# A change to a kernel

A Trainium2 kernel in raw Bass. Each change is traced through the code before it is run; then its result is given, and at the end why.

## The inputs

From the reference program:

~~~python
kernel_name = 'mk_gnn_resnorm_d4_gnn_r64_9f25eb'
~~~

The reference program's inputs, by name, type and shape:

~~~text
x: float32 [50000, 256]
src: int32 [25000]
dst: int32 [25000]
edge_type_16: int32 [25000]
edge_weight: float32 [25000]
L0_gnn_W_l: float32 [256, 256]
L0_gnn_b_l: float32 [256]
L0_gnn_W_r: float32 [256, 256]
L1_gnn_W1: float32 [16, 64, 4, 4]
L1_gnn_root1: float32 [256, 256]
L1_gnn_bias1: float32 [256]
L1_gnn_W2: float32 [16, 64, 4, 4]
L1_gnn_root2: float32 [256, 256]
L1_gnn_bias2: float32 [256]
L2_gnn_W: float32 [256, 256]
L2_gnn_b: float32 [256]
L3_gnn_W1: float32 [256, 256]
L3_gnn_b1: float32 [256]
L3_gnn_W2: float32 [256, 256]
L3_gnn_att_src: float32 [256]
L3_gnn_att_dst: float32 [256]
L3_gnn_b2: float32 [256]
~~~

## The kernel

This version passes the check below. Parts that the changes do not touch are left out, as marked.

~~~python
from contextlib import ExitStack
import concourse.bass as bass
from concourse import mybir
F32 = mybir.dt.float32
BF16 = mybir.dt.bfloat16
I32 = mybir.dt.int32
ALU = mybir.AluOpType
ACT = mybir.ActivationFunctionType
AX = mybir.AxisListType
P = 128
SLOTS = 4
BSLOTS = 4
R = 6
# ... lines 14 to 17 left out
class Counter:
    def __init__(self, sem):
        self.sem = sem
        self.base = 0
    def at(self, n):
        return n + self.base
    def close(self, steps):
        self.base += steps
def gnn_kernel(nc, A, out):
    x_in = A["x"]
    N, D = x_in.shape
    E = A["src"].shape[0]
    T = -(-E // P)
    EP = P * T
    FULLP = E // T
    RESTE = E - FULLP * T
    assert D == 256 and T % SLOTS == 0 and N < 256 * 256
    ITERS = T // SLOTS
    AUX = 4
    DW = D + AUX
    HEAD = N + 1
    AGGR = -(-(HEAD + P) // P) * P
    BATCH = P * R
    NBATCH = N // BATCH
    REST = N - NBATCH * BATCH
    assert 0 < REST <= P
    NT = NBATCH * R + 1
    C2 = D // P
    ctx = ExitStack()
    with ctx:
        def sb(name, shape, dt=F32, stack=ctx):
            return stack.enter_context(nc.sbuf_tensor(name, shape, dt))
        def counter(name):
# ... lines 51 to 57 stand in the diff
        agg_s = dram("agg_s", [AGGR, D])
        x1 = dram("x1", [N, D])
        y1 = dram("y1", [N, D])
        x2 = dram("x2", [N, D])
        x3 = dram("x3", [N, DW])
        y3 = dram("y3", [N, D])
        att = dram("att", [N, 2])
        ident = sb("ident", [P, P])
        identb = sb("identb", [P, P], BF16)
        lower = sb("lower", [P, P])
        lowerb = sb("lowerb", [P, P], BF16)
        upper = sb("upper", [P, P])
        ones = sb("ones", [P, P])
        onesb = sb("onesb", [P, P], BF16)
        iota = sb("iota", [P, D], BF16)
        rel_iota = sb("rel_iota", [P, 96], BF16)
        part = sb("part", [P, 1])
        zero_b = sb("zero_b", [P, D], BF16)
        mats = {n: sb("w_" + n, [P, C2, D]) for n in ("wl", "wr", "root1", "root2", "l2", "g1", "g2")}
        rel_w = [sb(f"rel_w{i}", [96, 1024], BF16) for i in range(2)]
        bias3 = {n: sb("b_" + n, [3, D], BF16) for n in ("bl", "bias1", "bias2", "b2")}
# ... lines 79 to 88 left out
        for o, s in ((ed, "d"), (es, "s")):
            o.same = sb("same_" + s, [P, T])
            o.gather = sb("gather_" + s, [P, T], I32)
            o.scatter = sb("scatter_" + s, [P, T], I32)
            o.head = sb("head_" + s, [P, 1], I32)
# ... lines 94 to 100 left out
        ed.dst = sb("dst_idx", [P, T], I32)
# ... lines 102 to 104 left out
        load = [counter(f"load{i}") for i in range(4)]
        put_head = counter("put_head")
        stored = [counter(f"stored{i}") for i in range(BSLOTS)]
        idx_ready = [counter(f"idx_ready{k}") for k in range(SLOTS)]
        gathered = [counter(f"gathered{k}") for k in range(SLOTS)]
        scattered = [counter(f"scattered{k}") for k in range(SLOTS)]
        msg_ready = [counter(f"msg_ready{k}") for k in range(SLOTS)]
        acc_ready = [counter(f"acc_ready{k}") for k in range(SLOTS)]
        row_ready = [counter(f"row_ready{k}") for k in range(SLOTS)]
        relw_ready = [counter(f"relw_ready{k}") for k in range(SLOTS)]
        prod_ready = [counter(f"prod_ready{k}") for k in range(SLOTS)]
        turned = [counter(f"turned{k}") for k in range(SLOTS)]
        turned_sb = [counter(f"turned_sb{k}") for k in range(SLOTS)]
        product = [counter(f"product{k}") for k in range(SLOTS)]
# ... lines 119 to 125 left out
        chain = counter("chain")
        pe_step = counter("pe_step")
        act_step = counter("act_step")
        pool_step = counter("pool_step")
        ready = counter("ready")
        cleared = counter("cleared")
        own_step = counter("own_step")
        deviation = counter("deviation")
        def link(eng, ins):
            chain.close(1)
            ins.then_inc(chain.sem, 1)
            eng.wait_ge(chain.sem, chain.base)
        with ExitStack() as tmp:
# ... lines 139 to 149 left out
            tp = tmp.enter_context(nc.psum_tensor("tp", [P, 4, 512], F32))
# ... lines 151 to 155 left out
            block = tmp.enter_context(nc.Block())
            @block.sync
            def _(sp):
                loads = 0
                for i, n in enumerate(("L0_gnn_W_l", "L0_gnn_W_r")):
                    sp.dma_start(w_raw[:, i], A[n].rearrange("(c p) n -> p c n", p=P)).then_inc(load[0].sem, 16)
                    loads += 1
                for n, src in plain.items():
                    sp.dma_start(mats[n][:, :, :], A[src].rearrange("(c p) n -> p c n", p=P)).then_inc(load[0].sem, 16)
                    loads += 1
                for i, n in enumerate(("L3_gnn_att_src", "L3_gnn_att_dst")):
                    for c in range(C2):
                        sp.dma_start(att_col[:, i, c:c + 1], A[n][c * P:(c + 1) * P].rearrange("(p a) -> p a", a=1)).then_inc(load[0].sem, 16)
                        loads += 1
                sp.dma_start(b_l2[:, :], A["L2_gnn_b"].rearrange("(a d) -> a d", a=1).broadcast_to([P, D])).then_inc(load[0].sem, 16)
                sp.dma_start(b_g1[:, :], A["L3_gnn_b1"].rearrange("(a d) -> a d", a=1).broadcast_to([P, D])).then_inc(load[0].sem, 16)
                loads += 2
                for i in range(4):
                    for k in range(3):
                        sp.dma_start(b_raw[k:k + 1, i, :], b_dram[i].rearrange("(a d) -> a d", a=1)).then_inc(load[0].sem, 16)
                        loads += 1
                sp.wait_ge(pool_step.sem, 1)
                for i, n in enumerate(("L1_gnn_W1", "L1_gnn_W2")):
                    for k in range(3):
                        for j in range(4):
                            sp.dma_start(rel_raw[32 * k:32 * k + RELS, i, j * D:(j + 1) * D].rearrange("r (b o) -> r b o", o=4),
                                         A[n].rearrange("r b i o -> i r b o")[j]).then_inc(load[1].sem, 16)
# ... lines 183 to 185 left out
            def _(pool):
                pool.memset(rel_raw[:, :, :], 0.0).then_inc(pool_step.sem, 1)
                pool.memset(ones[:, :], 1.0)
                pool.memset(onesb[:, :], 1.0)
                pool.memset(eps_col[:, 0:1], EPS / 4)
                pool.memset(eps_col[:, 1:2], EPS)
                pool.memset(zero_b[:, :], 0.0)
                pool.iota(iota[:, :], [[1, D]], base=0, channel_multiplier=0, allow_small_or_imprecise_dtypes=True)
                pool.iota(rel_iota[:, :], [[0, 3], [1, 32]], base=0, channel_multiplier=0, allow_small_or_imprecise_dtypes=True)
                pool.iota(part[:, :], [[0, 1]], base=0, channel_multiplier=1, allow_small_or_imprecise_dtypes=True).then_inc(pool_step.sem, 1)
                pool.wait_ge(pool_step.sem, 2)
                pool.affine_select(ident[:, :], ones[:, :], [[-1, P]], ALU.is_equal, 0.0, base=0, channel_multiplier=1)
                pool.affine_select(identb[:, :], onesb[:, :], [[-1, P]], ALU.is_equal, 0.0, base=0, channel_multiplier=1)
                pool.affine_select(lower[:, :], ones[:, :], [[1, P]], ALU.is_gt, 0.0, base=0, channel_multiplier=-1)
                pool.affine_select(lowerb[:, :], onesb[:, :], [[1, P]], ALU.is_gt, 0.0, base=0, channel_multiplier=-1)
                pool.affine_select(upper[:, :], ones[:, :], [[-1, P]], ALU.is_gt, 0.0, base=0, channel_multiplier=1).then_inc(pool_step.sem, 1)
            pool_step.close(3)
            @block.vector
            def _(dve):
                dve.wait_ge(pool_step.sem, 3)
# ... lines 206 to 208 left out
                for k in range(2):
                    link(dve, dve.tensor_tensor(sel[:, 3 + k:4 + k], sel[:, 3 + k:4 + k], sel[:, 4 + k:5 + k], ALU.subtract))
                dve.wait_ge(load[0].sem, load[0].base)
                link(dve, dve.tensor_scalar(w_raw[:, :, :, :], w_raw[:, :, :, :], 0.5, None, ALU.mult))
                link(dve, dve.tensor_scalar(b_raw[:, 0, :], b_raw[:, 0, :], 0.5, None, ALU.mult))
                for i in range(2):
                    for c in range(C2):
                        link(dve, dve.tensor_scalar(att_bc[:, i, c, :], ones[:, :], att_col[:, i, c:c + 1], None, ALU.mult))
                ready.close(1)
                dve.nop().then_inc(ready.sem, 1)
                link(dve, dve.tensor_copy(b_part[:, 0], b_raw[:, :, :]))
                link(dve, dve.tensor_tensor(b_raw[:, :, :], b_raw[:, :, :], b_part[:, 0], ALU.subtract))
                link(dve, dve.tensor_copy(b_part[:, 1], b_raw[:, :, :]))
                link(dve, dve.tensor_tensor(b_raw[:, :, :], b_raw[:, :, :], b_part[:, 1], ALU.subtract))
                link(dve, dve.tensor_copy(b_part[:, 2], b_raw[:, :, :]))
                for i, n in enumerate(names):
# ... lines 225 to 228 left out
                dve.wait_ge(load[1].sem, load[1].base)
                link(dve, dve.tensor_copy(rel_hi[:, :, :], rel_raw[:, :, :]))
                link(dve, dve.tensor_tensor(rel_raw[:, :, :], rel_raw[:, :, :], rel_hi[:, :, :], ALU.subtract))
                link(dve, dve.tensor_copy(rel_mid[:, :, :], rel_raw[:, :, :]))
                link(dve, dve.tensor_tensor(rel_raw[:, :, :], rel_raw[:, :, :], rel_mid[:, :, :], ALU.subtract))
# ... lines 234 to 239 left out
                for i, o in enumerate((mats["wl"], mats["wr"], w2t)):
                    dve.wait_ge(pe_step.sem, 1 + i)
                    for c in range(C2):
                        link(dve, dve.tensor_copy(o[:, c, :], tp[:, c, 0:D]))
                dve.wait_ge(pe_step.sem, 4)
                link(dve, dve.tensor_copy(va[:, :], bc[:, 0, 0:D]))
                link(dve, dve.tensor_copy(vb[:, :], bc[:, 1, 0:D]))
            @block.tensor
            def _(pe):
                pe.wait_ge(ready.sem, ready.base)
                done = chain.base - 2 - 6
                srcs = (lambda j, c: w_raw[:, 0, j, c * P:(c + 1) * P],
                        lambda j, c: w_raw[:, 1, j, c * P:(c + 1) * P],
                        lambda j, c: mats["g2"][:, j, c * P:(c + 1) * P])
                for i, s in enumerate(srcs):
                    if i:
                        pe.wait_ge(chain.sem, done + 2 * i)
                    for j in range(C2):
                        for c in range(C2):
                            ins = pe.transpose(tp[:, c, j * P:(j + 1) * P], s(j, c), ident[:, :])
                    ins.then_inc(pe_step.sem, 1)
                pe.wait_ge(chain.sem, done + 6)
                for i in range(2):
                    for c in range(C2):
# ... lines 264 to 383 stand in the diff
            def _(act):
                for c in primed:
                    act.sem_inc(c.sem, 1)
                    c.close(1)
# ... lines 388 to 411 stand in the diff
                prv = sb("prv_" + name, [P, T, 4], F32, tmp)
                rec = sb("cur_" + name, [P, T, 4], F32, tmp)
                nxt = sb("nxt_" + name, [P, T, 4], F32, tmp)
                diag = sb("diag_" + name, [P, 2, P], F32, tmp)
                f1 = sb("f1_" + name, [P, T], F32, tmp)
                f2 = sb("f2_" + name, [P, T], F32, tmp)
                samen = sb("samen_" + name, [P, T], F32, tmp)
                end = sb("end_" + name, [P, T], F32, tmp)
                inhead = sb("inhead_" + name, [P, T], F32, tmp)
                intail = sb("intail_" + name, [P, T], F32, tmp)
                back = sb("back_" + name, [P, P], F32, tmp)
                sameC = sb("sameC_" + name, [P, C, T], F32, tmp)
                samenC = sb("samenC_" + name, [P, C, T], F32, tmp)
                V = sb("V_" + name, [P, C, T], F32, tmp)
                fwd = sb("fwd_" + name, [P, C * T], F32, tmp)
                bwd = sb("bwd_" + name, [P, C * T], F32, tmp)
                runs = sb("runs_" + name, [P, 2, C], F32, tmp)
                ph = tmp.enter_context(nc.psum_tensor("ph_" + name, [P, 2, 512], F32))
                pc = tmp.enter_context(nc.psum_tensor("pc_" + name, [P, 2, 512], F32))
                marks = {}
                block = tmp.enter_context(nc.Block())
                @block.sync
                def _(sp):
                    for t_, r0 in ((prv, 0), (rec, 1), (nxt, 2)):
                        sp.dma_start(t_[:, :, :].rearrange("p t f -> p (t f)"),
                                     src_dram[r0:r0 + EP, :].rearrange("(p t) f -> p (t f)", p=P)).then_inc(load[0].sem, 16)
                load[0].close(48)
                @block.vector
                def _(dve):
                    dve.wait_ge(load[0].sem, load[0].base)
                    key, first, last = rec[:, :, 0], rec[:, 0, 0:1], rec[:, T - 1, 0:1]
                    link(dve, dve.tensor_tensor(o.same[:, :], key, prv[:, :, 0], ALU.is_equal))
                    link(dve, dve.memset(o.same[:, 0:1], 0.0))
                    link(dve, dve.tensor_tensor(samen[:, :], key, nxt[:, :, 0], ALU.is_equal))
                    link(dve, dve.tensor_scalar(end[:, :], samen[:, :], -1.0, 1.0, ALU.mult, ALU.add))
                    link(dve, dve.memset(samen[:, T - 1:T], 0.0))
                    link(dve, dve.tensor_scalar(inhead[:, :], key, first, None, ALU.is_equal))
                    link(dve, dve.tensor_scalar(intail[:, :], key, last, None, ALU.is_equal))
                    link(dve, dve.tensor_copy(o.gather[:, :], rec[:, :, 1]))
                    link(dve, dve.tensor_scalar(f1[:, :], part[:, :].broadcast_to([P, T]), float(HEAD), None, ALU.add))
                    link(dve, dve.tensor_tensor(f1[:, :], f1[:, :], key, ALU.subtract))
                    link(dve, dve.tensor_tensor(f1[:, :], f1[:, :], inhead[:, :], ALU.mult))
                    link(dve, dve.tensor_tensor(f1[:, :], f1[:, :], key, ALU.add))
                    link(dve, dve.tensor_scalar(f2[:, :], end[:, :], -FAR, FAR, ALU.mult, ALU.add))
                    link(dve, dve.tensor_tensor(o.scatter[:, :], f1[:, :], f2[:, :], ALU.add))
                    link(dve, dve.tensor_tensor(f1[:, 0:1], first, nxt[:, T - 1, 0:1], ALU.is_equal))
# ... lines 458 to 460 left out
                    marks["diag"] = chain.base
                    dve.wait_ge(pe_step.sem, pe_step.at(1))
                    link(dve, dve.scalar_tensor_tensor(o.carry[:, :], ph[:, 0, 0:P], last, lower[:, :], ALU.is_equal, ALU.mult))
                    link(dve, dve.scalar_tensor_tensor(back[:, :], ph[:, 1, 0:P], first, upper[:, :], ALU.is_equal, ALU.mult))
# ... lines 465 to 478 left out
                    dve.wait_ge(pe_step.sem, pe_step.at(2))
# ... lines 480 to 501 left out
                def _(pe):
                    pe.wait_ge(chain.sem, marks["diag"])
                    pe.matmul(ph[:, 0, 0:P], ones[:, :], diag[:, 0, :], start=True, stop=True)
                    pe.matmul(ph[:, 1, 0:P], ones[:, :], diag[:, 1, :], start=True, stop=True).then_inc(pe_step.sem, 1)
                    pe.wait_ge(chain.sem, marks["runs"])
                    pe.matmul(pc[:, 0, 0:C], o.carry[:, :], runs[:, 0, :], start=True, stop=True)
                    pe.matmul(pc[:, 1, 0:C], back[:, :], runs[:, 1, :], start=True, stop=True).then_inc(pe_step.sem, 1)
# ... lines 509 to 530 left out
        def edge_pass(name, o, table, tw, agg, aw, weight, matrix=None, bias=None, rel=None, with_aux=False):
            n_pe = 3 if matrix is not None else 1
            GATHER_LEAD = SLOTS + 2 if matrix is not None else SLOTS
            with ExitStack() as tmp:
# ... lines 535 to 540 left out
                ps = tmp.enter_context(nc.psum_tensor("ps_" + name, [P, 8, 512], F32))
# ... lines 542 to 550 left out
                marks = {}
                block = tmp.enter_context(nc.Block())
                @block.gpsimd
                def _(pool):
                    def gather(i, k):
                        pool.wait_ge(idx_ready[k].sem, idx_ready[k].at(i + 1))
                        pool.nop(nofuse=True)
                        pool.indirect_dma_start(
                            out=rows[:, k, :], out_offset=None, in_=table[:, :],
                            in_offset=bass.IndirectOffsetOnAxis(ap=gidx[:, k:k + 1], axis=0),
                            bounds_check=N - 1, oob_is_err=False).then_inc(gathered[k].sem, 16)
                    def scatter(i, k):
                        pool.wait_ge(res_ready[k].sem, res_ready[k].at(i + 1))
                        pool.nop(nofuse=True)
                        pool.indirect_dma_start(
                            out=agg[:, :], out_offset=bass.IndirectOffsetOnAxis(ap=sidx[:, k:k + 1], axis=0),
                            in_=res[:, k, :], in_offset=None,
                            bounds_check=HEAD + P - 1, oob_is_err=False).then_inc(scattered[k].sem, 16)
                    all_tiles(pool, (GATHER_LEAD, gather), (0, scatter))
                    pool.wait_ge(ready.sem, ready.at(1))
                    pool.indirect_dma_start(
                        out=agg[:, :], out_offset=bass.IndirectOffsetOnAxis(ap=o.head[:, 0:1], axis=0),
                        in_=headrow[:, :], in_offset=None, bounds_check=N - 1, oob_is_err=False).then_inc(put_head.sem, 16)
                    pool.wait_ge(put_head.sem, put_head.at(16))
                @block.sync
                def _(sp):
                    for k in range(SLOTS):
                        sp.wait_ge(scattered[k].sem, scattered[k].at(16 * ITERS))
                    sp.dma_start(headrow[:, :], agg[HEAD:HEAD + P, :]).then_inc(load[0].sem, 16)
                @block.scalar
                def _(act):
                    def weigh(i, k):
                        act.wait_ge(gathered[k].sem, gathered[k].at(i * 16 + 16))
                        act.wait_ge(msg_used[k].sem, msg_used[k].at(i))
                        w = rows[:, k, D:D + 1] if weight is None else weight[:, bass.ds(i * SLOTS + k, 1)]
                        act.activation(msg[:, k, :], rows[:, k, 0:D], ACT.Copy, scale=w).then_inc(msg_ready[k].sem, 1)
                    def next_index(i, k):
                        act.wait_ge(msg_ready[k].sem, msg_ready[k].at(i))
                        act.copy(gidx[:, k:k + 1], o.gather[:, bass.ds(i * SLOTS + k, 1)]).then_inc(idx_ready[k].sem, 1)
                    def turn_out(i, k):
                        act.wait_ge(turned[k].sem, turned[k].at(i + 1))
                        act.wait_ge(*before_slot(product, k, i))
                        act.copy(accT[:, k % 2, :], turn_ps[:, k % 2, :]).then_inc(turned_sb[k].sem, 1)
                    if matrix is None:
                        all_tiles(act, (0, weigh), (SLOTS, next_index))
                    else:
                        all_tiles(act, (3, weigh), (SLOTS + 3, next_index), (0, turn_out))
                        act.wait_ge(pe_step.sem, pe_step.at(2))
                        act.copy(accT[:, 0, :], turn_ps[:, 0, :]).then_inc(act_step.sem, 1)
                @block.vector
                def _(dve):
                    link(dve, dve.memset(acc[:, :, :], 0.0))
                    def multiply(i, k):
# ... lines 604 to 606 left out
                        for h in range(2):
                            ins = dve.tensor_tensor(
# ... lines 609 to 613 left out
                    def add(i, k):
# ... lines 615 to 627 left out
                        ins = dve.scalar_tensor_tensor(acc[:, k, 0:D], acc[:, (k - 1) % SLOTS, 0:D], o.same[:, t], new, ALU.mult, ALU.add)
                        if with_aux:
                            ins = dve.scalar_tensor_tensor(acc[:, k, D:aw], acc[:, (k - 1) % SLOTS, D:aw], o.same[:, t],
                                                           aux[:, t, :].rearrange("p a f -> p (a f)"), ALU.mult, ALU.add)
                        ins.then_inc(acc_ready[k].sem, 1)
                    def finish(i, k):
# ... lines 634 to 638 left out
                        if bias is not None:
                            ins = dve.tensor_tensor(res[:, k, 0:D], out_ps[:, k % 2, :], bias[:, :], ALU.add)
                        else:
                            ins = dve.tensor_copy(res[:, k, 0:D], out_ps[:, k % 2, :])
# ... lines 643 to 662 left out
                def _(pe):
                    def turn(i, k):
                        pe.wait_ge(*before_slot(turned_sb, k, i))
                        pe.wait_ge(acc_ready[k].sem, acc_ready[k].at(i + 1))
                        for c in range(C2):
                            ins = pe.transpose(turn_ps[:, k % 2, c * P:(c + 1) * P], acc[:, k, c * P:(c + 1) * P], ident[:, :])
                        ins.then_inc(turned[k].sem, 1)
                    def multiply(i, k):
                        pe.wait_ge(*before_slot(row_ready, k, i))
                        pe.wait_ge(turned_sb[k].sem, turned_sb[k].at(i + 1))
                        for c in range(C2):
                            ins = pe.matmul(out_ps[:, k % 2, :], accT[:, k % 2, c * P:(c + 1) * P], matrix[:, c, :],
                                            start=(c == 0), stop=(c == C2 - 1))
                        ins.then_inc(product[k].sem, 1)
                    def spread(i, k):
                        pe.wait_ge(*before_slot(prod_ready, k, i))
                        for h in range(2):
                            ins = pe.matmul(rel_ps[:, 2 * (k % 2) + h, :], rel_hot[:, bass.ds((i * SLOTS + k) * P, P)],
                                            rel[:, h * 512:(h + 1) * 512], start=True, stop=True)
                        ins.then_inc(relw_ready[k].sem, 1)
                    def block_sum(i, k):
                        pe.wait_ge(*before_slot(acc_ready, k, i))
                        pe.wait_ge(prod_ready[k].sem, prod_ready[k].at(i + 1))
                        for j in range(4):
                            ins = pe.matmul(out_ps[:, k % 2, :], ident[:, :], prod[:, k % 2, j * D:(j + 1) * D], start=(j == 0), stop=(j == 3))
# ... lines 688 to 696 left out
                    if matrix is not None:
                        pe.wait_ge(turned_sb[SLOTS - 2].sem, turned_sb[SLOTS - 2].at(ITERS))
                        pe.wait_ge(chain.sem, marks["carried"])
                        for c in range(C2):
                            ins = pe.transpose(ps[:, 0, c * P:(c + 1) * P], carried[:, c * P:(c + 1) * P], ident[:, :])
# ... lines 702 to 704 left out
                        for c in range(C2):
                            ins = pe.matmul(ps[:, 3, 0:D], accT[:, 0, c * P:(c + 1) * P], matrix[:, c, :], start=(c == 0), stop=(c == C2 - 1))
# ... lines 707 to 748 left out
        def node_pass(name, ins, target, kind, matrix=None, bias=None):
# ... lines 750 to 754 left out
            with ExitStack() as tmp:
# ... lines 756 to 763 left out
                junk = sb(f"junk_{name}", [P, 2, R, 2, D], BF16, tmp) if kind == "gcn" else None
                xT = sb(f"xT_{name}", [P, 2, PAIRS, 512], F32, tmp)
                ps = tmp.enter_context(nc.psum_tensor("ps_" + name, [P, 8, 512], F32))
                turn_ps, out_ps = ps[:, 0:PAIRS, :], ps[:, PAIRS:2 * PAIRS, :]
                eps = eps_col[:, 0:1] if kind == "sage" else eps_col[:, 1:2]
                block = tmp.enter_context(nc.Block())
# ... lines 770 to 776 left out
                def _(sp):
                    def fetch(i, s, n, pp, r):
                        sp.wait_ge(batch_done[s].sem, batch_done[s].at(i))
                        sp.nop(nofuse=True)
                        for j, (a, w) in enumerate(ins):
                            sp.dma_start(inp[s][j][0:pp, 0:r, :].rearrange("p r d -> p (r d)"), view(a, n, pp, r)).then_inc(load[s].sem, 16)
                    batches(sp, (0, fetch))
                if matrix is not None:
                    @block.tensor
                    def _(pe):
# ... lines 787 to 812 left out
                def _(act):
# ... lines 814 to 856 left out
                def _(dve):
                    def join(i, s, n, pp, r):
# ... lines 859 to 865 left out
                        for g, m in pairs(r):
                            for q in range(2 * g, 2 * g + m):
                                w = dinv[0:pp, bass.ds(n * R + q, 1)] if kind == "gcn" else own[0:pp, s, q:q + 1]
                                last = dve.scalar_tensor_tensor(own_in[0:pp, q, 0:D], own_in[0:pp, q, 0:D], w, ag[0:pp, q, 0:D], ALU.mult, ALU.add)
                            last.then_inc(pre_ready[g].sem, 1)
                    def combine(i, s, n, pp, r):
# ... lines 872 to 880 left out
                        for g, m in pairs(r):
# ... lines 882 to 887 left out
                            if kind == "gcn":
                                for q in range(a, b):
                                    last = dve.scalar_tensor_tensor(us[0:pp, q, :], o_ps[:, q - a, :], dinv[0:pp, bass.ds(n * R + q, 1)],
# ... lines 891 to 903 left out
                        for g, m in pairs(r):
# ... lines 905 to 907 left out
                            for q in range(2 * g, 2 * g + m):
# ... lines 909 to 911 left out
                                for j, v in ((0, va), (1, vb)):
                                    last = dve.scalar_tensor_tensor(junk[0:pp, s % 2, q, j, :], us[0:pp, q, :], 0.0, v[0:pp, :], ALU.max, ALU.mult,
                                                                    accum_out=attb[0:pp, s, q, j:j + 1])
# ... lines 915 to 965 left out
        def one_hot_relations():
            with ExitStack() as tmp:
                hot = sb("hot_rel", [P, SLOTS, 96], BF16, tmp)
                ps = tmp.enter_context(nc.psum_tensor("ps_rel", [P, SLOTS, 1024], BF16))
                block = tmp.enter_context(nc.Block())
                @block.vector
                def _(dve):
                    with dve.Fori(0, ITERS) as i:
                        for k in range(SLOTS):
                            dve.wait_ge(turned[k].sem, turned[k].at(i))
                            dve.tensor_scalar(hot[:, k, :], rel_iota[:, :], ed.rel[:, bass.ds(i * SLOTS + k, 1)], None, ALU.is_equal).then_inc(msg_ready[k].sem, 1)
                @block.tensor
                def _(pe):
                    with pe.Fori(0, ITERS) as i:
                        for k in range(SLOTS):
                            pe.wait_ge(turned_sb[k].sem, turned_sb[k].at(i))
                            pe.wait_ge(msg_ready[k].sem, msg_ready[k].at(i + 1))
                            pe.transpose(ps[0:96, k, 0:P], hot[:, k, :], identb[:, :]).then_inc(turned[k].sem, 1)
                @block.scalar
                def _(act):
                    with act.Fori(0, ITERS) as i:
                        for k in range(SLOTS):
                            act.wait_ge(turned[k].sem, turned[k].at(i + 1))
                            act.copy(rel_hot[:, bass.ds((i * SLOTS + k) * P, P)], ps[0:96, k, 0:P]).then_inc(turned_sb[k].sem, 1)
# ... lines 990 to 992 left out
        def attention():
            BIG = 1e30
            with ExitStack() as tmp:
# ... lines 996 to 1002 left out
                ps = tmp.enter_context(nc.psum_tensor("ps_att", [P, 4, 512], F32))
# ... lines 1004 to 1006 left out
                def _(pool):
                    with pool.Fori(0, ITERS) as i:
                        for k in range(SLOTS):
                            pool.wait_ge(idx_ready[k].sem, idx_ready[k].at(i + 1))
                            pool.nop(nofuse=True)
                            for j in range(2):
                                pool.indirect_dma_start(
                                    out=rowa[:, k, j, :], out_offset=None, in_=att[:, :],
                                    in_offset=bass.IndirectOffsetOnAxis(ap=gidx[:, k, j:j + 1], axis=0),
                                    bounds_check=N - 1, oob_is_err=False).then_inc(gathered[k].sem, 16)
# ... lines 1017 to 1075 left out
                def _(act):
                    act.wait_ge(chain.sem, marks["sub"])
                    act.activation(e[:, :], e[:, :], ACT.Exp).then_inc(act_step.sem, 1)
                    act.activation(es_[:, :], es_[:, :], ACT.Exp).then_inc(act_step.sem, 1)
                @block.tensor
                def _(pe):
                    pe.wait_ge(chain.sem, marks["diag"])
                    for j in range(2):
                        ins = pe.matmul(ps[:, j, 0:P], ones[:, :], diag[:, j, :], start=True, stop=True)
                    ins.then_inc(pe_step.sem, 1)
                    pe.wait_ge(chain.sem, marks["sums"])
                    pe.matmul(ps[:, 2, 0:1], ed.carry[:, :], f[:, T - 1:T], start=True, stop=True, skip_group_check=True)
                    pe.matmul(ps[:, 2, 1:2], ed.back[:, :], b[:, 0:1], start=True, stop=True, skip_group_check=True).then_inc(pe_step.sem, 1)
# ... lines 1089 to 1128 left out
~~~

## The check

Each version is built for the chip and then run in the instruction-level simulator with its race detector on. The run must end, and the outputs must be finite and agree with the reference within bounds. A version can fail by a data race, a semaphore race, a deadlock, NaN or inf, wrong values, a read of memory that it has not written, or a refusal by the build. The simulator fills memory that was never written with NaN and refuses most reads of bytes that still belong to an earlier tile. The race detector takes semaphore waits and drains, with what follows from them, as order. Queue order serves between TensorE's matmuls and transposes, except in the row-tile case below; on another engine it does not order a compute instruction's write after an earlier compute instruction's read, whatever the distance. It also counts as data races, when nothing orders them, two engines on one PSUM bank and 32-partition quadrant, reads included; two matmuls from different row tiles of one tiling mode into one bank and quadrant; and two Pool instructions in which different Q7 cores both read or both write the same 16 partitions, the cores being counted from each operand's start partition. A wait on an engine's compute instruction covers its earlier compute instructions. Most reads of SBUF or PSUM bytes last written under another tensor's name are refused, padding included.

## Change 1, to the kernel above

~~~diff
--- before.py
+++ after.py
@@ -51,7 +51,8 @@
             return Counter(ctx.enter_context(nc.semaphore(name)))
         def dram(name, shape, dt=F32):
             return nc.dram_tensor(name, shape, dt, kind="Internal").ap()
-        sorted_lo = dram("sorted_lo", [EP + 2, 4])
+        sorted_lo = [dram(f"sorted_lo{j}", [EP + 2, 4]) for j in range(2)]
+        first_round = dram("first_round", [SLOTS + BSLOTS, 4])
         by_dst = dram("by_dst", [EP + 2, 4])
         by_src = dram("by_src", [EP + 2, 4])
         agg_d = dram("agg_d", [AGGR, DW])
@@ -264,120 +265,21 @@
                         ins = pe.matmul(bc[:, i, 0:D], att_bc[:, i, c, :], w2t[:, c, :], start=(c == 0), stop=(c == C2 - 1))
                 ins.then_inc(pe_step.sem, 1)
                 pe_step.close(4)
-        def sort_pass(name, columns, digit, target):
-            with ExitStack() as tmp:
-                rec = sb(f"rec_{name}", [P, T, 4], F32, tmp)
-                raw = sb(f"raw_{name}", [P, 3, T], I32, tmp)
-                key = sb(f"key_{name}", [P, T], I32, tmp)
-                dig_i = sb(f"digi_{name}", [P, T], I32, tmp)
-                dig = sb(f"dig_{name}", [P, T], F32, tmp)
-                hot = sb(f"hot_{name}", [P, SLOTS, D], BF16, tmp)
-                hist = sb(f"hist_{name}", [P, D], BF16, tmp)
-                total = sb(f"total_{name}", [P, D], F32, tmp)
-                place = sb(f"place_{name}", [P, D], F32, tmp)
-                junk = sb(f"junk_{name}", [P, D], F32, tmp)
-                rank = sb(f"rank_{name}", [P, SLOTS], F32, tmp)
-                to = sb(f"to_{name}", [P, SLOTS], I32, tmp)
-                out_rec = sb(f"outrec_{name}", [P, SLOTS, 4], F32, tmp)
-                ph = tmp.enter_context(nc.psum_tensor(f"ph_{name}", [P, 3, 512], F32))
-                n_load = 1 if columns is None else 2 * len(columns)
-                chain0 = {}
-                block = tmp.enter_context(nc.Block())
-                @block.sync
-                def _(sp):
-                    if columns is None:
-                        sp.dma_start(rec[:, :, :].rearrange("p t f -> p (t f)"),
-                                     sorted_lo[1:EP + 1, :].rearrange("(p t) f -> p (t f)", p=P)).then_inc(load[0].sem, 16)
-                    else:
-                        sp.wait_ge(ready.sem, ready.at(1))
-                        for i, src in enumerate(columns):
-                            sp.dma_start(raw[0:FULLP, i, :], src[0:FULLP * T].rearrange("(p t) -> p t", t=T)).then_inc(load[0].sem, 16)
-                            sp.dma_start(raw[FULLP:FULLP + 1, i, 0:RESTE], src[FULLP * T:E].rearrange("(a t) -> a t", a=1)).then_inc(load[0].sem, 16)
-                load[0].close(16 * n_load)
-                @block.vector
-                def _(dve):
-                    if columns is not None:
-                        dve.memset(raw[:, 1:3, :], 0)
-                        dve.memset(rec[:, :, 3:4], 0.0)
-                        dve.memset(raw[:, 0, :], N).then_inc(ready.sem, 1)
-                    dve.wait_ge(load[0].sem, load[0].base)
-                    for i in range(3 if columns is not None else 0):
-                        link(dve, dve.tensor_copy(rec[:, :, i], raw[:, i, :]))
-                    link(dve, dve.tensor_copy(key[:, :], rec[:, :, 0]))
-                    op, by = (ALU.bitwise_and, 255) if digit == 0 else (ALU.logical_shift_right, 8)
-                    link(dve, dve.tensor_scalar(dig_i[:, :], key[:, :], by, None, op))
-                    link(dve, dve.tensor_copy(dig[:, :], dig_i[:, :]))
-                    with dve.Fori(0, ITERS) as i:
-                        for k in range(SLOTS):
-                            dve.wait_ge(product[k].sem, product[k].at(i))
-                            dve.tensor_scalar(hot[:, k, :], iota[:, :], dig[:, bass.ds(i * SLOTS + k, 1)], None, ALU.is_equal).then_inc(msg_ready[k].sem, 1)
-                    dve.wait_ge(pe_step.sem, pe_step.at(1))
-                    link(dve, dve.tensor_copy(hist[:, :], ph[:, 0, 0:D]))
-                    chain0["hist"] = chain.base
-                    dve.wait_ge(pe_step.sem, pe_step.at(2))
-                    link(dve, dve.tensor_copy(total[:, :], ph[:, 2, 0:D]))
-                    link(dve, dve.tensor_tensor_scan(place[:, :], ones[:, 0:1].broadcast_to([P, D]), total[:, :], 0.0, ALU.mult, ALU.add))
-                    link(dve, dve.tensor_tensor(place[:, :], place[:, :], total[:, :], ALU.subtract))
-                    link(dve, dve.tensor_tensor(place[:, :], place[:, :], ph[:, 1, 0:D], ALU.add))
-                    with dve.Fori(0, ITERS) as i:
-                        for k in range(SLOTS):
-                            before_k = acc_ready[(k - 1) % SLOTS]
-                            dve.tensor_scalar(hot[:, k, :], iota[:, :], dig[:, bass.ds(i * SLOTS + k, 1)], None, ALU.is_equal).then_inc(turned[k].sem, 1)
-                            dve.wait_ge(turned[k].sem, turned[k].at(i + 1))
-                            dve.wait_ge(before_k.sem, before_k.at(i + (k > 0)))
-                            dve.scalar_tensor_tensor(junk[:, :], place[:, :], 1.0, hot[:, k, :], ALU.mult, ALU.mult, accum_out=rank[:, k:k + 1]).then_inc(turned_sb[k].sem, 1)
-                            dve.wait_ge(turned_sb[k].sem, turned_sb[k].at(i + 1))
-                            dve.tensor_tensor(place[:, :], place[:, :], hot[:, k, :], ALU.add).then_inc(acc_ready[k].sem, 1)
-                            dve.wait_ge(scattered[k].sem, scattered[k].at(i * 16))
-                            dve.tensor_copy(out_rec[:, k, :], rec[:, bass.ds(i * SLOTS + k, 1), :].rearrange("p a f -> p (a f)"))
-                            dve.tensor_scalar(to[:, k:k + 1], rank[:, k:k + 1], 1.0, None, ALU.add).then_inc(row_ready[k].sem, 1)
-                if columns is not None:
-                    ready.close(1)
-                @block.tensor
-                def _(pe):
-                    pe.matmul(ph[:, 0, 0:D], identb[:, :], zero_b[:, :], start=True, stop=False)
-                    with pe.Fori(0, ITERS) as i:
-                        for k in range(SLOTS):
-                            pe.wait_ge(msg_ready[k].sem, msg_ready[k].at(i + 1))
-                            pe.matmul(ph[:, 0, 0:D], identb[:, :], hot[:, k, :], start=False, stop=False).then_inc(product[k].sem, 1)
-                    pe.matmul(ph[:, 0, 0:D], identb[:, :], zero_b[:, :], start=False, stop=True).then_inc(pe_step.sem, 1)
-                    pe.wait_ge(chain.sem, chain0["hist"])
-                    pe.matmul(ph[:, 1, 0:D], lowerb[:, :], hist[:, :], start=True, stop=True)
-                    pe.matmul(ph[:, 2, 0:D], onesb[:, :], hist[:, :], start=True, stop=True).then_inc(pe_step.sem, 1)
-                @block.gpsimd
-                def _(pool):
-                    with pool.Fori(0, ITERS) as i:
-                        for k in range(SLOTS):
-                            pool.wait_ge(row_ready[k].sem, row_ready[k].at(i + 1))
-                            pool.nop(nofuse=True)
-                            pool.indirect_dma_start(
-                                out=target[:, :], out_offset=bass.IndirectOffsetOnAxis(ap=to[:, k:k + 1], axis=0),
-                                in_=out_rec[:, k, :], in_offset=None, bounds_check=EP, oob_is_err=False).then_inc(scattered[k].sem, 16)
-                    for k in range(SLOTS):
-                        pool.wait_ge(scattered[k].sem, scattered[k].at(16 * ITERS))
-                for k in range(SLOTS):
-                    product[k].close(ITERS); msg_ready[k].close(ITERS); acc_ready[k].close(ITERS)
-                    turned[k].close(ITERS); turned_sb[k].close(ITERS); row_ready[k].close(ITERS)
-                    scattered[k].close(16 * ITERS)
-                pe_step.close(2)
         primed_dma = scattered
         primed = [c for group in (idx_ready, msg_ready, acc_ready, row_ready, turned, turned_sb, product,
                                   pre_ready, relw_ready, prod_ready, batch_done, batch_out) for c in group]
         with ExitStack() as tmp:
-            zeros = sb("zeros", [P, 28 * DW], F32, tmp)
             edge_key = sb("edge_key", [1, 4], F32, tmp)
             block = tmp.enter_context(nc.Block())
-            Q = AGGR // P
-            assert Q % 28 == 0
             @block.vector
             def _(dve):
-                dve.memset(edge_key[:, :], -1.0)
-                dve.memset(zeros[:, :], 0.0).then_inc(ready.sem, 1)
+                dve.memset(edge_key[:, :], -1.0).then_inc(ready.sem, 1)
             @block.gpsimd
             def _(pool):
                 pool.wait_ge(ready.sem, ready.at(1))
+                for k, c in enumerate(primed_dma):
+                    pool.dma_start(first_round[k:k + 1, :], edge_key[:, :]).then_inc(c.sem, 16)
                 for c in primed_dma:
-                    pool.dma_start(sorted_lo[0:1, :], edge_key[:, :]).then_inc(c.sem, 16)
                     pool.wait_ge(c.sem, 16)
                     c.close(16)
             @block.scalar
@@ -388,24 +290,160 @@
             @block.sync
             def _(sp):
                 sp.wait_ge(ready.sem, ready.at(1))
-                for a, w in ((agg_d, DW), (agg_s, D)):
-                    v = a.rearrange("(p q r) d -> q p (r d)", p=P, r=28)
-                    for q in range(Q // 28):
-                        sp.dma_start(v[q], zeros[:, 0:28 * w]).then_inc(cleared.sem, 16)
-                for c in stored:
-                    sp.dma_start(sorted_lo[EP + 1:EP + 2, :], edge_key[:, :]).then_inc(c.sem, 16)
-                    sp.wait_ge(c.sem, 16)
-                    c.close(16)
+                for k, c in enumerate(stored):
+                    sp.dma_start(first_round[SLOTS + k:SLOTS + k + 1, :], edge_key[:, :]).then_inc(c.sem, 16)
                 for a in (by_dst, by_src):
                     for r in (0, EP + 1):
                         sp.dma_start(a[r:r + 1, :], edge_key[:, :]).then_inc(cleared.sem, 16)
-                sp.wait_ge(cleared.sem, cleared.at(16 * (2 * (Q // 28) + 4)))
-            cleared.close(16 * (2 * (Q // 28) + 4))
+                for c in stored:
+                    sp.wait_ge(c.sem, 16)
+                    c.close(16)
+                sp.wait_ge(cleared.sem, cleared.at(64))
+            cleared.close(64)
             ready.close(1)
-        sort_pass("d0", (A["dst"], A["src"], A["edge_type_16"]), 0, sorted_lo)
-        sort_pass("d1", None, 1, by_dst)
-        sort_pass("s0", (A["src"], A["dst"]), 0, sorted_lo)
-        sort_pass("s1", None, 1, by_src)
+        LISTS = 2
+        TURNS = SLOTS // LISTS
+        ORDER = [(t, j) for t in range(TURNS) for j in range(LISTS)]
+        Q = AGGR // P
+        assert T % TURNS == 0 and Q % 28 == 0
+        def sort_pass(name, digit, targets, clear, cw):
+            columns = ((A["dst"], A["src"], A["edge_type_16"]), (A["src"], A["dst"]))
+            with ExitStack() as tmp:
+                zeros = sb(f"zeros_{name}", [P, 28 * cw], F32, tmp)
+                rec = sb(f"rec_{name}", [P, LISTS, T, 4], F32, tmp)
+                raw = sb(f"raw_{name}", [P, 3, T], I32, tmp)
+                key = sb(f"key_{name}", [P, LISTS, T], I32, tmp)
+                dig_i = sb(f"digi_{name}", [P, LISTS, T], I32, tmp)
+                dig = sb(f"dig_{name}", [P, LISTS, T], F32, tmp)
+                hot = sb(f"hot_{name}", [P, SLOTS, D], BF16, tmp)
+                hist = sb(f"hist_{name}", [P, LISTS, D], BF16, tmp)
+                total = sb(f"total_{name}", [P, LISTS, D], F32, tmp)
+                place = sb(f"place_{name}", [P, LISTS, D], F32, tmp)
+                junk = sb(f"junk_{name}", [P, LISTS, D], F32, tmp)
+                rank = sb(f"rank_{name}", [P, SLOTS], F32, tmp)
+                to = sb(f"to_{name}", [P, SLOTS], I32, tmp)
+                out_rec = sb(f"outrec_{name}", [P, SLOTS, 4], F32, tmp)
+                ph = tmp.enter_context(nc.psum_tensor(f"ph_{name}", [P, LISTS, 3, 512], F32))
+                n_load = LISTS if digit else 6
+                ROUNDS = T // TURNS
+                marks = {}
+                block = tmp.enter_context(nc.Block())
+                @block.sync
+                def _(sp):
+                    if digit:
+                        for j in range(LISTS):
+                            sp.dma_start(rec[:, j, :, :].rearrange("p t f -> p (t f)"),
+                                         sorted_lo[j][1:EP + 1, :].rearrange("(p t) f -> p (t f)", p=P)).then_inc(load[0].sem, 16)
+                    else:
+                        sp.wait_ge(ready.sem, ready.at(1))
+                        for i, src in enumerate(columns[0]):
+                            sp.dma_start(raw[0:FULLP, i, :], src[0:FULLP * T].rearrange("(p t) -> p t", t=T)).then_inc(load[0].sem, 16)
+                            sp.dma_start(raw[FULLP:FULLP + 1, i, 0:RESTE], src[FULLP * T:E].rearrange("(a t) -> a t", a=1)).then_inc(load[0].sem, 16)
+                    sp.wait_ge(load[0].sem, load[0].at(16 * n_load))
+                    sp.wait_ge(pool_step.sem, pool_step.at(1))
+                    v = clear.rearrange("(p q r) d -> q p (r d)", p=P, r=28)
+                    for q in range(Q // 28):
+                        sp.dma_start(v[q], zeros[:, :]).then_inc(cleared.sem, 16)
+                    sp.wait_ge(cleared.sem, cleared.at(16 * (Q // 28)))
+                load[0].close(16 * n_load)
+                cleared.close(16 * (Q // 28))
+                @block.vector
+                def _(dve):
+                    if not digit:
+                        dve.memset(raw[:, 2, :], 0)
+                        dve.memset(rec[:, :, :, 3:4], 0.0)
+                        dve.memset(raw[:, 0:2, :], N).then_inc(ready.sem, 1)
+                    dve.wait_ge(load[0].sem, load[0].base)
+                    if not digit:
+                        for j in range(LISTS):
+                            for f, i in enumerate((j, 1 - j, 2)):
+                                link(dve, dve.tensor_copy(rec[:, j, :, f], raw[:, i, :]))
+                            link(dve, dve.tensor_scalar(rec[:, j, :, 1], rec[:, j, :, 1], float(N - 1), None, ALU.min))
+                    link(dve, dve.tensor_copy(key[:, :, :], rec[:, :, :, 0]))
+                    op, by = (ALU.logical_shift_right, 8) if digit else (ALU.bitwise_and, 255)
+                    link(dve, dve.tensor_scalar(dig_i[:, :, :], key[:, :, :], by, None, op))
+                    link(dve, dve.tensor_copy(dig[:, :, :], dig_i[:, :, :]))
+                    def one_hot(i, t, j, c):
+                        k = j * TURNS + t
+                        dve.tensor_scalar(hot[:, k, :], iota[:, :], dig[:, j, bass.ds(i * TURNS + t, 1)], None, ALU.is_equal).then_inc(c[k].sem, 1)
+                    with dve.Fori(0, ROUNDS) as i:
+                        for t, j in ORDER:
+                            k = j * TURNS + t
+                            dve.wait_ge(product[k].sem, product[k].at(i))
+                            one_hot(i, t, j, msg_ready)
+                    dve.wait_ge(pe_step.sem, pe_step.at(1))
+                    link(dve, dve.tensor_copy(hist[:, :, :], ph[:, :, 0, 0:D]))
+                    marks["hist"] = chain.base
+                    dve.wait_ge(pe_step.sem, pe_step.at(2))
+                    link(dve, dve.tensor_copy(total[:, :, :], ph[:, :, 2, 0:D]))
+                    for j in range(LISTS):
+                        link(dve, dve.tensor_tensor_scan(place[:, j, :], ones[:, 0:1].broadcast_to([P, D]), total[:, j, :], 1.0, ALU.mult, ALU.add))
+                    link(dve, dve.tensor_tensor(place[:, :, :], place[:, :, :], total[:, :, :], ALU.subtract))
+                    link(dve, dve.tensor_tensor(place[:, :, :], place[:, :, :], ph[:, :, 1, 0:D], ALU.add))
+                    with dve.Fori(0, ROUNDS) as i:
+                        for t in range(TURNS):
+                            for j in range(LISTS):
+                                one_hot(i, t, j, turned)
+                            for j in range(LISTS):
+                                k, before = j * TURNS + t, acc_ready[j * TURNS + (t - 1) % TURNS]
+                                dve.wait_ge(turned[k].sem, turned[k].at(i + 1))
+                                dve.wait_ge(before.sem, before.at(i + (t > 0)))
+                                dve.wait_ge(relw_ready[k].sem, relw_ready[k].at(i))
+                                dve.scalar_tensor_tensor(junk[:, j, :], place[:, j, :], 1.0, hot[:, k, :], ALU.mult, ALU.mult, accum_out=rank[:, k:k + 1]).then_inc(turned_sb[k].sem, 1)
+                            for j in range(LISTS):
+                                k = j * TURNS + t
+                                dve.wait_ge(turned_sb[k].sem, turned_sb[k].at(i + 1))
+                                dve.tensor_tensor(place[:, j, :], place[:, j, :], hot[:, k, :], ALU.add).then_inc(acc_ready[k].sem, 1)
+                if not digit:
+                    ready.close(1)
+                @block.scalar
+                def _(act):
+                    with act.Fori(0, ROUNDS) as i:
+                        for t, j in ORDER:
+                            k = j * TURNS + t
+                            act.wait_ge(scattered[k].sem, scattered[k].at(i * 16))
+                            act.copy(out_rec[:, k, :], rec[:, j, bass.ds(i * TURNS + t, 1), :].rearrange("p a f -> p (a f)")).then_inc(row_ready[k].sem, 1)
+                            act.wait_ge(turned_sb[k].sem, turned_sb[k].at(i + 1))
+                            act.copy(to[:, k:k + 1], rank[:, k:k + 1]).then_inc(relw_ready[k].sem, 1)
+                @block.tensor
+                def _(pe):
+                    for j in range(LISTS):
+                        pe.matmul(ph[:, j, 0, 0:D], identb[:, :], zero_b[:, :], start=True, stop=False)
+                    with pe.Fori(0, ROUNDS) as i:
+                        for t, j in ORDER:
+                            k = j * TURNS + t
+                            pe.wait_ge(msg_ready[k].sem, msg_ready[k].at(i + 1))
+                            pe.matmul(ph[:, j, 0, 0:D], identb[:, :], hot[:, k, :], start=False, stop=False).then_inc(product[k].sem, 1)
+                    for j in range(LISTS):
+                        ins = pe.matmul(ph[:, j, 0, 0:D], identb[:, :], zero_b[:, :], start=False, stop=True)
+                    ins.then_inc(pe_step.sem, 1)
+                    pe.wait_ge(chain.sem, marks["hist"])
+                    for j in range(LISTS):
+                        pe.matmul(ph[:, j, 1, 0:D], lowerb[:, :], hist[:, j, :], start=True, stop=True)
+                        ins = pe.matmul(ph[:, j, 2, 0:D], onesb[:, :], hist[:, j, :], start=True, stop=True)
+                    ins.then_inc(pe_step.sem, 1)
+                @block.gpsimd
+                def _(pool):
+                    pool.memset(zeros[:, :], 0.0).then_inc(pool_step.sem, 1)
+                    with pool.Fori(0, ROUNDS) as i:
+                        for t, j in ORDER:
+                            k = j * TURNS + t
+                            pool.wait_ge(row_ready[k].sem, row_ready[k].at(i + 1))
+                            pool.wait_ge(relw_ready[k].sem, relw_ready[k].at(i + 1))
+                            pool.nop(nofuse=True)
+                            pool.indirect_dma_start(
+                                out=targets[j][:, :], out_offset=bass.IndirectOffsetOnAxis(ap=to[:, k:k + 1], axis=0),
+                                in_=out_rec[:, k, :], in_offset=None, bounds_check=EP, oob_is_err=False).then_inc(scattered[k].sem, 16)
+                    for k in range(SLOTS):
+                        pool.wait_ge(scattered[k].sem, scattered[k].at(16 * ROUNDS))
+                for k in range(SLOTS):
+                    for c in (product, msg_ready, acc_ready, turned, turned_sb, row_ready, relw_ready):
+                        c[k].close(ROUNDS)
+                    scattered[k].close(16 * ROUNDS)
+                pe_step.close(2)
+                pool_step.close(1)
+        sort_pass("lo", 0, sorted_lo, agg_d, DW)
+        sort_pass("hi", 1, (by_dst, by_src), agg_s, D)
         def prepare(o, src_dram, name, with_rel):
             C = RELS + 1 if with_rel else 1
             with ExitStack() as tmp:
~~~

### Trace

1. The diff, hunk by hunk.
 - Hunk 1: DRAM `sorted_lo` becomes a list of two tensors, and `first_round` [8, 4] is new.
 - Hunk 2 removes the old `sort_pass`. It also cuts `zeros` and its memset from the prime block and points the priming DMAs of `scattered` at `first_round`.
 - Hunk 3: the priming DMAs of `stored` go to `first_round` rows 4 to 7, and `cleared` counts 64. A new `sort_pass` sorts two lists at once. It has `rec` [P, 2, T, 4], `ph` [P, 2, 3, 512], a scalar block that fills `out_rec` and `to`, and `relw_ready` between ACT, DVE and Pool. `zeros` is filled by Pool and stored by SP. It is called twice instead of four times.

2. Priming. `first_round[k:k+1]` for k = 0..3 comes from Pool, and rows 4..7 from SP. The rows are disjoint and nothing reads them. `edge_key` is memset with `.then_inc(ready.sem, 1)`, and both queues wait `ready.at(1)`. `by_dst` and `by_src` have two edge rows each: 4 × 16 = 64, which matches `cleared.at(64)`. ACT gives every `primed` counter value 1 and base 1, and `relw_ready` is in that list, so `relw_ready[k].at(0)` passes in round 0. Counts agree.

3. Edge rows of `sorted_lo`. Were rows 0 and EP+1 needed? The only read is `sorted_lo[j][1:EP + 1, :]`, and the scatter writes indices 1..EP. Neither row is touched.

4. Space. `ph` is 2 × 3 banks = 6 of 8, and the edge passes open 8 at a time, so no PSUM tensor persists. In SBUF `rec`, `raw`, `key`, `dig_i` and `dig` take 32T + 12T + 24T = 68T bytes, plus 29,120 for `zeros` and about 10 KiB of others. `prepare` already holds several [P, C, T] fp32 tensors. The total of the persistent tensors is in lines left out, so no sum is formed.

5. Loads for digit 0. `raw[:, 2, :]` and field 3 of `rec` are memset, then `raw[:, 0:2, :]` increments `ready`. The wait on it covers the earlier ones, so the DMAs follow all three. Six DMAs give 96 = 16 * n_load. Padding is N in columns 0 and 1, and `ALU.min` with N-1 keeps field 1 a legal gather index. Padded edges keep key N, so they aggregate into row N. List 1 takes `(1, 0, 2)`, so its field 0 is src and its field 1 dst.

6. Histogram loop, T/2 rounds. For (t, j), k = 2j + t. DVE waits `product[k].at(i)` and PE waits `msg_ready[k].at(i + 1)`. In round 0 the first wait is met by priming. In round 1 it needs the matmul of round 0, and the last round is alike. The two accumulation groups are in banks 0 and 3, so one `start=True` does not clear the other's bits; the Trainium skill's PSUM page confines the clear to one 2 KiB bank. DVE reads those banks only after `pe_step.at(1)`. PE writes banks 1, 2, 4 and 5 after `marks["hist"]`, and DVE reads them after `pe_step.at(2)`. No collision.

7. Ranks. The scan starts at 1.0, so inclusive minus total is exclusive + 1. The old `+ 1.0` on the rank is gone, and `to` = rank copies the same number. Values stay below 2^24.

8. DVE rank loop. Is `hot[:, k, :]` overwritten before its last reader is done? At (i+1, t=0) the one-hot writes slot 2j. Its last reader is the `place` add of (i, 0), and step (i, 1) waited on `acc_ready[2j].at(i + 1)`. At (i+1, t=1) slot 2j+1 was read by the add of (i, 1), and step (i+1, 0) waited on `acc_ready[2j+1].at(i + 1)`. `place` read then write: `turned_sb[k].at(i + 1)` sits between. `junk[:, j]` is covered by the same wait. `rank[k]` rewrite: `relw_ready[k].at(i)` follows ACT's read of the previous round. Each of these has its wait.

9. `out_rec` and `to`. ACT waits `scattered[k].at(i * 16)` before rewriting either, and Pool waits for both `row_ready[k].at(i + 1)` and `relw_ready[k].at(i + 1)`. In round 1 ACT needs the completed 16 of round 0. The output side is ordered.

10. What orders ACT's input? The copy reads `rec[:, j, bass.ds(i * TURNS + t, 1), :]`. In the removed version this copy was on DVE, behind `dve.wait_ge(load[0].sem, load[0].base)` and the `link` waits. Now ACT's first lines, with i = 0, t = 0, j = 0, k = 0, are:
 - `act.wait_ge(scattered[k].sem, scattered[k].at(i * 16))`: the value is already the base, so it passes at block entry.
 - `act.copy(out_rec[:, 0, :], rec[:, 0, 0, :])`.
 The wait `turned_sb[k].at(i + 1)`, which would carry DVE's history, comes only after this copy.

11. Writers of those bytes in pass "lo": `dve.memset(rec[:, :, :, 3:4], 0.0)` and, after six DMAs have landed, the linked `tensor_copy(rec[:, j, :, f], raw[:, i, :])` and the linked `tensor_scalar` on `rec[:, j, :, 1]`. ACT has no wait on `load[0]`, `chain`, `ready` or `msg_ready`. The Trainium skill's architecture page says that the engines are independent streams that synchronise only through semaphores, so nothing places the DVE writes before the ACT read. For k = 0 the read is unordered against every one of them.

12. Do later ACT reads recover? After the first `turned_sb[0].at(1)`, DVE has passed all its writes of both lists, so the copies for k = 2, 1, 3 and all later rounds are ordered. Only element (j = 0, t = 0) of round 0 is bare, which is one record per partition, 128 in all. In pass "hi" the same first copy races with the load DMA into `rec[:, 0]`, since ACT does not wait `load[0]` there either.

13. Consequences on a real schedule. ACT starts at once while DVE still waits about 2 µs for DMA, so the copied record is unwritten or leftover SBUF. That could also show as a refused read. The unordered pair exists on every schedule.

14. Remaining places. Pool memsets `zeros`, SP waits `pool_step.at(1)` before storing, and `cleared` counts 16·(Q//28) and closes by the same amount. Each clear covers its whole aggregate tensor before any edge pass. `ready.close(1)` runs only for digit 0, matching its single increment. Every counter closes by ROUNDS.

15. Weighing. The finding is step 10: ACT's first copy of `rec` has lost the load wait that its DVE form had. It is certain and met at the start of the first sort pass. A read of unwritten or foreign bytes (G) is another face of the same missing wait. The forecast is a data race on `rec` between ACT's read and the DVE or DMA writes.

Verdict before the run: it fails with a data race (chance of passing: 4 in 100).

### Result

The version read memory that it had not written, or went out of bounds.

~~~text
RuntimeError: Attempt to read data for sbuf tensor rec_lo (id: 71) accessed memory that's potentially conflicting with
  - b_raw (line 49, 
~~~

## Trying a fix

Steps 10 to 13 found this. The refused tensor `rec_lo` is pass "lo"'s `rec`, read by ACT's first copy; `b_raw`, allocated by line 49's helper, last wrote some of those bytes. The message is cut after "line 49,". ACT needs DVE's completed `rec`, and in "hi" the load too.

~~~diff
--- before.py
+++ after.py
@@ -361,4 +361,5 @@
                             link(dve, dve.tensor_scalar(rec[:, j, :, 1], rec[:, j, :, 1], float(N - 1), None, ALU.min))
                     link(dve, dve.tensor_copy(key[:, :, :], rec[:, :, :, 0]))
+                    marks["rec"] = chain.base
                     op, by = (ALU.logical_shift_right, 8) if digit else (ALU.bitwise_and, 255)
                     link(dve, dve.tensor_scalar(dig_i[:, :, :], key[:, :, :], by, None, op))
@@ -399,4 +400,5 @@
                 @block.scalar
                 def _(act):
+                    act.wait_ge(chain.sem, marks["rec"])
                     with act.Fori(0, ROUNDS) as i:
                         for t, j in ORDER:
~~~

The marked `key` copy follows the load wait and every DVE write of `rec`, so one wait on `chain` orders ACT's reads in both passes. Later `chain` increments come after the counted one through `link`, and nothing before the mark depends on ACT, so no deadlock or semaphore race arises. The counter totals and space are unchanged. A second fault could still show in the rank loop or the clearing, though their printed waits match. Chance of passing: 88 in 100.

The patched version passed the check.

The run confirms that one wait clears the refusal and that no second fault shows in this check; the patched version was not run on a chip. The printed part of the message names no reader; the passing run, which differs only in ACT's wait, shows that the reader was ACT. The patch cures the fault in both passes. ACT also waits for the copy into `key`, which only reads `rec`, so that small overlap is given up; the rest of the change stays. The printed code shows no other place to mend.

## Why change 1 failed

Engines are ordered only by semaphores, as the Trainium skill's architecture page says; the rule on bytes last written under another name comes from the stated check. In the removed code the copy stood on DVE, behind the `load[0]` wait and the `link` chain.

A chip would be harmed: ACT would likely copy a stale first record per partition into `out_rec`, and Pool would scatter it to `sorted_lo[0]`. That is not run on a chip.

The trace in hindsight. Steps 10 to 12 found the cause. Step 15 is wrong in its forecast of a data race, which the verdict repeats; its remark that a refused read is another face of the same missing wait is right. It did not weigh that the read itself could be refused as it executes, before any race was reported. Step 13 already had ACT starting while DVE waited on DMA. In pass lo nothing printed writes fields 0 to 2 of `rec` before those loads land, so the first read meets never-written or foreign bytes. Most reads of bytes last written under another name are refused, and ACT's copy is such a read.

Step 14 is also wrong where it says that every counter closes by `ROUNDS`: `scattered[k]` closes by `16 * ROUNDS`, `pe_step` by 2 and `pool_step` by 1, and each of these matches its increments. Step 4 formed no sum for space, but the run got as far as executing.

To carry over. When a copy moves to another engine, list the waits its old queue had passed before it, and check the first trip, where primed counters let it through. If the unguarded read runs before the first write of a fresh buffer and its bytes were last written under another name, this check can refuse the read before it reports a race.
